# A change to a kernel

A Trainium2 kernel in raw Bass. Each change is traced through the code before it is run; then its result is given, and at the end why.

## The inputs

From the reference program:

~~~python
kernel_name = 'mk_xattn_ffn_d1_seqx_r4_17b2b6'
~~~

The reference program's inputs, by name, type and shape:

~~~text
x: float32 [1, 2048, 256]
ctx_1024: float32 [1, 1601, 256]
L0_xattn_w1: float32 [256, 1024]
L0_xattn_b1: float32 [1024]
L0_xattn_w2: float32 [1024, 256]
L0_xattn_b2: float32 [256]
L0_xattn_g1: float32 [256]
L0_xattn_beta1: float32 [256]
L0_xattn_g2: float32 [256]
L0_xattn_beta2: float32 [256]
L0_xattn_g3: float32 [256]
L0_xattn_beta3: float32 [256]
L0_ffn_wg: float32 [8, 256]
L0_ffn_w1: float32 [8, 512, 256]
L0_ffn_w3: float32 [8, 512, 256]
L0_ffn_w2: float32 [8, 256, 512]
~~~

## The kernel

This version passes the check below. Parts that the changes do not touch are left out, as marked.

~~~python
import numpy as np
import concourse.bass as bass
from concourse import mybir
from contextlib import ExitStack
F32, F16, U32, I32 = mybir.dt.float32, mybir.dt.float16, mybir.dt.uint32, mybir.dt.int32
ALU = mybir.AluOpType
ACT = mybir.ActivationFunctionType
X = mybir.AxisListType.X
P = 128
S, D = 2048, 256
L = 1601
DFF = 1024
NE, NI = 8, 512
TOP = 2
NT = S // P
# ... lines 16 to 20 left out
CH = 4 * P
TB = 4
NB = NT // TB
def full_tiles(blocks):
    return -(-(blocks * TB * TOP * P - NE * (P - 1)) // P)
PHASES = ((NB - 2, 0, full_tiles(NB - 2)),
# ... lines 27 to 35 left out
NJ = (TOP * S + NE * (P - 1)) // P
# ... lines 37 to 39 left out
RING, AHEAD, BEHIND = 4, 6, 3
SPARE = 4
def xattn_ffn_moe(nc, x, z, zT, w1, w2, wgT, we, b1, rows, out):
    with ExitStack() as ctx:
        def sb(name, shape, dt=F32):
            return ctx.enter_context(nc.sbuf_tensor(name, shape, dt))
        def sem(name):
            return ctx.enter_context(nc.semaphore(name))
# ... lines 48 to 63 left out
        vec = sb("vec", [P, 5, D])
# ... lines 65 to 81 left out
        xin = sb("xin", [P, 2, TB, D])
# ... lines 83 to 117 left out
        nrm = sb("nrm", [P, 2, D])
# ... lines 119 to 143 left out
        vals = sb("vals", [P, 3, NT, TOP], F16)
# ... lines 145 to 151 left out
        def inside(buf, at, shape, dt=F32):
            n = int(np.prod(shape[1:]))
            v = buf[:].rearrange("p a b -> p (a b)")[:, at:at + n].bitcast(dt)
            names = " ".join("abc"[:len(shape) - 1])
            return v.rearrange(f"p ({names}) -> p {names}", **{k: d for k, d in zip("abc", shape[1:])})
        lg = inside(u, 0, [P, TB, NE])
        top = inside(u, 32, [P, TB, 8])
        topi = inside(u, 64, [P, TB, 8], U32)
# ... lines 160 to 169 stand in the diff
        rgate = inside(qst, 5 * NJ, [P, NJ])
        differ = inside(qst, 6 * NJ, [P, NJ])
        before = inside(qst, 7 * NJ, [P, NJ], U32)
        tkey = inside(qst, 8 * NJ, [P, NJ])
        N2 = PHASES[2][2] - PHASES[2][1]
        padi = inside(qst, 9 * NJ, [P, 24])
        padded = inside(qst, 9 * NJ + 24, [P, N2])
        gf = inside(qst, 9 * NJ + 48, [P, TB, TOP])
        slotf = inside(qst, 9 * NJ + 56, [P, TB, TOP])
        sloti = inside(qst, 9 * NJ + 64, [P, TB, TOP], U32)
        rowi = inside(qst, 9 * NJ + 72, [P, TB, TOP], U32)
        bsum = inside(qst, 9 * NJ + 80, [P, NE])
        keys = inside(qst, 9 * NJ + 89, [P, NT, TOP])
        flat16 = qst[:].rearrange("p a b -> p (a b)").bitcast(F16)
        run = flat16[:, 18 * NJ + 242:18 * NJ + 242 + NB * NE].rearrange("p (j e) -> p j e", e=NE)
        places = flat16[:, 18 * NJ + 274:18 * NJ + 274 + NT * TOP].rearrange("p (t c) -> p t c", c=TOP)
# ... lines 186 to 197 left out
        ps = [ctx.enter_context(nc.psum_tensor(f"ps{n}", [P, CH], F32)) for n in range(8)]
        C_CH = -(-L // CH)
# ... lines 200 to 216 left out
        sm = {n: sem(n) for n in names}
# ... lines 218 to 252 left out
        def wait(eng, name, n):
            eng.wait_ge(sm[name], n)
# ... lines 255 to 268 left out
        def split_lo(dve, piece, g, q):
            dve.wait_ge(sm["st_hi"], g + 1)
            nc.vector.scalar_tensor_tensor(piece[3], piece[1](q), piece[4], piece[2], ALU.mult,
                                           ALU.subtract).then_inc(sm["st_lo"], 1)
# ... lines 273 to 320 left out
        def rest_lo(dve, m):
            piece = expert_piece(rest[m])
            wait(dve, "st_hi", G_FF + m + 1)
            nc.vector.scalar_tensor_tensor(piece[3], rest_place(m)[0], piece[4], piece[2], ALU.mult,
                                           ALU.subtract).then_inc(sm["st_lo"], 1)
# ... lines 326 to 330 left out
        AFTER = {5: 0, 9: 1, 13: 2, NT - 1: 3}
        AFTER_OF = {u: i for i, u in AFTER.items()}
        FIRST = {5: 0, 9: 1, 13: 2}
# ... lines 334 to 359 left out
        SELF_PIECES.update({s: 2 - s % 2 for s in range(25, 33)})
        SELF_PIECES.update({s: 1 for s in range(33, NG)})
        assert sum(SELF_PIECES.values()) == N_SELF
# ... lines 363 to 370 stand in the diff
        def q_cols(t):
            if t < 2:
                return psQ[t][:, P:P + D]
            return psT[0][:, :D] if t == 2 else psO[t % 2][:, D:]
        def psU(f):
            return ps[(f + 1) % 3]
        def spare(n):
            return 2 - 2 * (n % 2)
        def h_bank(j, half):
            return ps[3] if j < NB - 1 else ps[spare(H_AT) + half]
# ... lines 381 to 389 stand in the diff
        def last_bank(a):
            return ps[2 - 2 * ((NJ - 1) % 2) + a][:].bitcast(F16)[:, :CH]
        def x_bank(s):
            return psT[s % 2][:, D:].bitcast(F16)
        block = ctx.enter_context(nc.Block())
        def store_x1(sp, j):
            wait(sp, "n_x1", j + 1)
# ... lines 397 to 403 left out
        def _(sp):
            def load_x(b, name):
                sp.dma_start(xin[:, b % 2], x[b * TB * P:(b + 1) * TB * P, :].rearrange("(m p) d -> p m d", p=P)
# ... lines 407 to 416 left out
            sp.dma_start(vec[:].rearrange("p a d -> p (a d)"), rows[:5 * D].partition_broadcast(P)).then_inc(sm["vec_in"], 16)
# ... lines 418 to 425 left out
            def turn(t, p):
                a, b = TURNS[p]
                q = t % 2
                sp.wait_ge(sm["c_lo"], C_CH * t + (p + 1 if p < 2 else C_CH))
# ... lines 430 to 464 left out
            def act_turn(n):
# ... lines 466 to 468 left out
                wait(sp, "e_alo", n + 1)
# ... lines 470 to 474 left out
                rest_load(sp, m)
            store_x1(sp, 2)
            store_h(sp, 2)
# ... lines 478 to 484 stand in the diff
            wait(sp, "e_add0", 16 * ((NJ + 1) // 2))
            wait(sp, "e_add1", 16 * (NJ // 2))
        @block.gpsimd
        def _(pool):
# ... lines 489 to 511 left out
            def l0_vlo(b):
                wait(pool, "l0_vhi", b + 1)
                g.tensor_tensor(yvl[:, b * TB:(b + 1) * TB, :], y[:, b * TB:(b + 1) * TB, :],
                                yvh[:, b * TB:(b + 1) * TB, :D], ALU.subtract).then_inc(sm["l0_vlo"], 1)
# ... lines 516 to 537 left out
            def bc(row, n=TB):
                return vec[:, row, :].unsqueeze(1).broadcast_to([P, n, D])
# ... lines 540 to 542 left out
            def ln_affine(pre, i, q, row):
                pool.wait_ge(sm[pre + "rstd"], i + 1)
                g.tensor_scalar(nrm[:, q, :], u[:, q, :], mv[:, q, 0:1], rstd[:, q, :], ALU.subtract,
                                ALU.mult).then_inc(sm[pre + "nrm"], 1)
                pool.wait_ge(sm[pre + "nrm"], i + 1)
                g.tensor_tensor(nrm[:, q, :], nrm[:, q, :], vec[:, row, :], ALU.mult).then_inc(sm[pre + "gam"], 1)
                pool.wait_ge(sm[pre + "gam"], i + 1)
                g.tensor_tensor(y[:, i, :], nrm[:, q, :], vec[:, row + 1, :], ALU.add).then_inc(sm[pre + "y"], 1)
# ... lines 551 to 553 left out
            def s_affine(j):
                b = y[:, j * TB:(j + 1) * TB, :]
                wait(pool, "s_nrm", TB * (j + 1))
                g.tensor_tensor(b, b, bc(0), ALU.mult).then_inc(sm["s_gam"], 1)
                wait(pool, "s_gam", j + 1)
                g.tensor_tensor(b, b, bc(1), ALU.add).then_inc(sm["s_y"], 1)
# ... lines 560 to 570 left out
            wait(pool, "fill_out", 16 * 2 * SPARE)
            s_rstd(NB - 1)
            s_affine(NB - 1)
            def blk(j):
# ... lines 575 to 598 stand in the diff
                if j:
                    wait(pool, "r_logit", j)
                for m in range(TB):
                    g.tensor_scalar(h4[:, m, :], blk(j)[:, m, :], mv4[:, m, 0:1], rstd4[:, m:m + 1],
                                    ALU.subtract, ALU.mult).then_inc(sm["m_h"], 1)
            for i in range(NT):
                if i == 1:
                    wait(pool, "vec_in", 32)
                if i - 3 in FIRST and i != NT - 1:
                    h_norm(FIRST[i - 3])
# ... lines 609 to 622 stand in the diff
                return PHASES[p][0] * TB * P if p < 2 else S + SPARE * P
            def gather(n):
                if n >= RING:
                    wait(pool, "e_xtr", n - RING + 1)
                p = phase_of(n)
                wait(pool, "h_out", 16 * PHASES[p][0])
                wait(pool, "x1_out", 16 * min(NB - 1, PHASES[p][0]))
                wait(pool, "r_list", p + 1)
                g.indirect_dma_start(xg[:, n % RING, :], None, hrow[:rows_of(p), :],
                                     bass.IndirectOffsetOnAxis(ridx[:, n:n + 1], 0)).then_inc(sm[f"e_x{n % RING}"], 16)
            def add(n):
                p = phase_of(n)
                wait(pool, "x1_out", 16 * PHASES[p][0])
                if n in (1, 2) or n == PHASES[p][1] > 0:
                    wait(pool, f"e_add{1 - n % 2}", 16 * ((n - 1) // 2 + 1))
                elif n:
# ... lines 639 to 642 left out
                    g.tensor_tensor(gap[:, n:n + 1], expo[:, 0:1], expo[:, 0:1], ALU.mult)
                if 2 <= n < NJ - 1:
                    wait(pool, f"e_add{n % 2}", 16 * (n // 2))
# ... lines 646 to 661 stand in the diff
        def _(act_):
            a = nc.scalar
            def copy(o, i):
                return a.activation(o, i, ACT.Copy)
            def l0_his(b):
                for k in range(KD):
                    wait(act_, "l0_tr", KD * b + k + 1)
                    copy(yT[:, 0, k, b * TB:(b + 1) * TB, :],
                         ps[2 + k][:].rearrange("p (m t) -> p m t", m=TB)).then_inc(sm["l0_hi"], 1)
                copy(yvh[:, b * TB:(b + 1) * TB, :D], y[:, b * TB:(b + 1) * TB, :]).then_inc(sm["l0_vhi"], 1)
            def c_exps(t, c):
                q, w = t % 2, CW[c]
                act_.wait_ge(sm["c_bias"], t + 1)
                a.activation(row_cols(q, 0, c), ps[c][:, :w], ACT.Exp, bias=nbias[:, q, :], scale=SM)
                a.activation(ps[c][:, :w], ps[c][:, :w], ACT.Exp, bias=nbias[:, q, :], scale=SM,
# ... lines 677 to 680 left out
            def s_exps(s):
                w = width_of(GROUPS[s][1])
                wait(act_, "s_scores", s + 1)
                a.activation(p16[:, s % 4, 0, :w], ps[s % 2][:, :w], ACT.Exp, bias=shift[:], scale=SM).then_inc(sm["s_exp"], 1)
                a.activation(ps[s % 2][:, :w], ps[s % 2][:, :w], ACT.Exp, bias=shift[:], scale=SM).then_inc(sm["s_exp"], 1)
# ... lines 686 to 729 left out
            def h_copy(j, n):
                wait(act_, "h_tr", 2 * j + n + 1)
                copy(hT[:, 2 * n:2 * n + 2].rearrange("p m a k c -> p (m a k c)"),
                     h_bank(j, n)[:].bitcast(F16)).then_inc(sm["h_cp"], 1)
            def gates(j):
                wait(act_, "r_dl", j + 1)
                a.activation(ex[:], dl[:], ACT.Exp).then_inc(sm["r_exp"], 1)
            def rest_his(m):
                if m == 0:
                    act_.wait_ge(sm["c_scores"], C_CH * NT)
# ... lines 740 to 742 left out
            def ffn(u):
                j = UNITS[u][0]
                for f in range(KF):
                    relu(u, f)
                    if u in (1, 2) and f in (2, 3):
# ... lines 748 to 758 stand in the diff
            wait(act_, "b1_in", 16)
            for i in range(NT):
                if i not in AFTER:
# ... lines 762 to 766 left out
                else:
                    c_exps(i + 1, 0)
                    y_hi(u)
                    for c in range(1, C_CH):
# ... lines 771 to 774 left out
                        h_hi(u - 1)
                ffn(u)
                if not last:
# ... lines 778 to 784 stand in the diff
            def silu(n, q):
                act_.wait_ge(sm["e_up"], n + 1)
                a.activation(sil[:, q, :], ps[2 * q][:], ACT.Silu, scale=1.0 / WS).then_inc(sm["e_sil"], 1)
            def act_hi(n, s):
# ... lines 789 to 791 left out
                copy(arow[:, s, 0, :], ps[2 * (s % 2) + 1][:]).then_inc(sm["e_ahi"], 1)
# ... lines 793 to 795 left out
                    x_copy(n + 1, 1 - s % 2)
                act_hi(n, s)
            x_copy(0, 0)
# ... lines 799 to 804 stand in the diff
                    h_copy(NB - 1, 0)
                    h_copy(NB - 1, 1)
                x_copy(n + 1, 1 - n % 2)
                act_hi(n, n % RING)
                if n == H_AT - 1:
                    h_hi(NB - 1)
                if n == LOGITS_AT:
                    gates(NB - 1)
            for n in range(E_LOOP, NJ):
# ... lines 814 to 818 left out
        def _(pe):
# ... lines 820 to 848 left out
            def c_scores(t_, cs, first=False):
# ... lines 850 to 852 left out
                for c in cs:
                    if not first and t_ - 2 in FIRST:
# ... lines 855 to 857 left out
                        elif u:
                            wait(pe, "r_rk", u)
                            if u > 1:
                                wait(pe, "r_used", u - 1)
                    if first:
                        wait(pe, "s_lo", NG - 1 + c if c < 2 else 1)
                    else:
                        pe.wait_ge(sm["c_lo"], C_CH * (t_ - 1) + c + 1)
# ... lines 866 to 919 left out
            def c_pv(i):
# ... lines 921 to 927 left out
                if i - 1 in FIRST:
                    wait(pe, "n_u", TB * (FIRST[i - 1] + 1))
# ... lines 930 to 956 left out
            def up(u, f):
# ... lines 958 to 960 left out
                if u < 4 and f < 3:
                    pe.wait_ge(sm["c_lo"], C_CH * min(AFTER_OF[u] + 1, NT - 1) + (f + 1) % 3 + 1)
# ... lines 963 to 986 left out
            def h_trans(j, half):
                wait(pe, "m_hlo", j + 1)
                if j < NB - 1:
                    pe.wait_ge(sm["c_lo"], C_CH * min(AFTER_OF[j + 1] + 2, NT))
                if half and j < NB - 1:
                    wait(pe, "h_cp", 2 * j + 1)
                for m in range(2):
                    for a in range(2):
                        for k in range(KD):
                            c = (m * 2 * KD + a * KD + k) * P
                            r = t.transpose(h_bank(j, half)[:].bitcast(F16)[:, c:c + P],
                                            hs[:, 2 * half + m, a, k * P:(k + 1) * P], ident16[:])
                r.then_inc(sm["h_tr"], 1)
            def logits(j):
                wait(pe, "h_cp", 2 * (j + 1))
                for m in range(TB):
                    for k in range(KD):
                        r = mm3(lg_cols(j)[:, m * NE:(m + 1) * NE], lambda a: hT[:, m, a, k, :],
                                lambda b: wgs[:, b, k, :], k == 0, k == KD - 1)
                r.then_inc(sm["r_logit"], 1)
            def ranks(j):
                wait(pe, "consts", 23)
                wait(pe, "r_cho", j + 1)
                if j:
                    wait(pe, "r_run", j)
                for m in range(TB):
                    n = j * TB + m
                    o = rk_cols(j)[:, m * NE:(m + 1) * NE]
                    r = t.matmul(o, tri[:], cho[:, n, :], start=True, stop=n == 0)
                    for b in range(m):
                        r = t.matmul(o, ones[:], cho[:, j * TB + b, :], start=False, stop=j == 0 and b == m - 1)
                    if j:
                        r = t.matmul(o, ones[:], run[:, j - 1, :], start=False, stop=True)
                r.then_inc(sm["r_rank"], 1)
            def counts(p):
                wait(pe, "r_run", PHASES[p][0])
                t.matmul(count_cols(p), ones[:], run[:, PHASES[p][0] - 1, :], start=True,
                         stop=True).then_inc(sm["r_count"], 1)
            def make_lists(p):
                wait(pe, "r_made", p + 1)
                n = TB * TOP
                for k in range(pairs_of(p)):
                    r = t.matmul(list_cols(p), hot_rows(k // n)[:, k % n, :],
                                 spread(p)[:, k].rearrange("p a n -> p (a n)"),
                                 start=k == 0, stop=k == pairs_of(p) - 1)
                r.then_inc(sm["r_listed"], 1)
# ... lines 1033 to 1088 left out
            def e_ups(n, q):
                at = expert[n]
                pe.wait_ge(sm["e_xcp"], n + 1)
                if not (isinstance(n, int) and n < 2):
                    pe.wait_ge(sm["e_alo"], n - 1)
# ... lines 1094 to 1120 left out
            c_pv(NT - 1)
            up(3, 5)
            down(3, 2, i)
# ... lines 1124 to 1131 stand in the diff
            y_trans(4, i)
            down(3, 7, i)
# ... lines 1134 to 1170 stand in the diff
                if banks:
                    banks()
                e_ups(n, q)
                if between:
                    wait(pe, "e_alo", n)
# ... lines 1176 to 1180 left out
            def h_pair(j):
                h_trans(j, 0)
                h_trans(j, 1)
            def routed(j):
                ranks(j)
                counts(j - (NB - 3))
            def routing_read(j):
# ... lines 1188 to 1194 stand in the diff
                read[at] = lambda p=p: wait(pe, "r_list", p + 1)
            for n in range(2, E_LOOP):
                e_step(n, n % RING, True, work.get(n), read.get(n - 1))
            for n in range(E_LOOP, NJ):
                e_step(n, n % RING, n + 1 < NJ)
            def last_turn():
                for a, done in enumerate(("e_ahi", "e_alo")):
# ... lines 1202 to 1211 left out
        def _(dve):
            v = nc.vector
            links = [0]
            def link(ins):
                links[0] += 1
                ins.then_inc(sm["chain"], 1)
                dve.wait_ge(sm["chain"], links[0])
            def normalise(pre, src, q, i):
                dve.wait_ge(sm[pre + "rstd"], i + 1)
                v.tensor_scalar(nrm[:, q, :], src, mv[:, q, 0:1], rstd[:, q, :], ALU.subtract,
                                ALU.mult).then_inc(sm[pre + "nrm"], 1)
            def aggregate4(pre, b):
# ... lines 1224 to 1226 left out
                v.tensor_scalar(veps4[:], mv4[:, :, 1], EPS, None, ALU.add).then_inc(sm[pre + "var"], 1)
            def normalise4(pre, src, dst, b, done):
                wait(dve, pre + "rstd", b + 2 if pre == "l0_" else b + 1)
                for m in range(TB):
                    v.tensor_scalar(dst(m), src(m), mv4[:, m, 0:1], rstd4[:, m:m + 1], ALU.subtract,
                                    ALU.mult).then_inc(sm[done], 1)
# ... lines 1233 to 1242 left out
            def l0_los(b):
                for k in range(KD):
                    wait(dve, "l0_hi", KD * b + k + 1)
                    v.tensor_tensor(yT[:, 1, k, b * TB:(b + 1) * TB, :],
                                    ps[2 + k][:].rearrange("p (m t) -> p m t", m=TB),
                                    yT[:, 0, k, b * TB:(b + 1) * TB, :], ALU.subtract).then_inc(sm["l0_lo"], 1)
            def pair_stats(h):
# ... lines 1250 to 1256 left out
                v.tensor_scalar(veps4[:, 2 * h:2 * h + 2], mv4[:, 2 * h:2 * h + 2, 1], EPS, None,
                                ALU.add).then_inc(sm["l0_var"], 1)
            def pair_norm(h):
                wait(dve, "l0_rstd", h + 1)
                for m in (2 * h, 2 * h + 1):
                    v.tensor_scalar(y[:, m, :], y[:, m, :], mv4[:, m, 0:1], rstd4[:, m:m + 1], ALU.subtract,
                                    ALU.mult).then_inc(sm["l0_nrm"], 1)
# ... lines 1264 to 1269 left out
            def maxes(pre, q, c, w, scores):
                dve.wait_ge(sm[pre + "scores"], scores)
                v.tensor_reduce(cmax[:, q, c:c + 1], ps[c][:, :w], X, ALU.max).then_inc(sm[pre + "cmax"], 1)
            def bias(pre, q, n, i, count):
                dve.wait_ge(sm[pre + "cmax"], count)
                v.tensor_reduce(nmax[:, q, :], cmax[:, q, :n], X, ALU.max, negate=True).then_inc(sm[pre + "nmax"], 1)
                dve.wait_ge(sm[pre + "nmax"], i + 1)
                v.tensor_scalar(nbias[:, q, :], nmax[:, q, :], SM, None, ALU.mult).then_inc(sm[pre + "bias"], 1)
            def sums(pre, q, n, i, count):
                dve.wait_ge(sm[pre + "exp"], count)
                v.tensor_reduce(rsum[:, q, :], esum[:, q, :n], X, ALU.add).then_inc(sm[pre + "rsum"], 1)
                dve.wait_ge(sm[pre + "rsum"], i + 1)
                v.reciprocal(rinv[:, q, :], rsum[:, q, :]).then_inc(sm[pre + "rinv"], 1)
            def residual(pre, i, q):
                dve.wait_ge(sm[pre + "rinv"], i + 1)
                if i > 1:
                    dve.wait_ge(sm[pre + "nrm"], i - 1)
                dve.wait_ge(sm[pre + "pv"], i + 1)
                v.scalar_tensor_tensor(u[:, q, :], psO[q][:, :D], rinv[:, q, :], y[:, i, :], ALU.mult,
                                       ALU.add).then_inc(sm[pre + "u"], 1)
# ... lines 1290 to 1297 left out
            def row_var(pre, i, q):
                dve.wait_ge(sm[pre + "agg"], i + 1)
                v.tensor_scalar(veps[:, q, :], mv[:, q, 1:2], EPS, None, ALU.add).then_inc(sm[pre + "var"], 1)
# ... lines 1301 to 1306 left out
            def q_lo(t):
                dve.wait_ge(sm["c_qhi"], t + 1)
                v.tensor_tensor(qT[:, t % 2, 1, :, :], q_cols(t).rearrange("p (k t) -> p k t", k=KD),
                                qT[:, t % 2, 0, :, :], ALU.subtract).then_inc(sm["c_qlo"], 1)
# ... lines 1311 to 1316 left out
            def s_los(s):
                w = width_of(GROUPS[s][1])
                wait(dve, "s_exp", 2 * (s + 1))
                v.tensor_tensor(p16[:, s % 4, 1, :w], ps[s % 2][:, :w], p16[:, s % 4, 0, :w],
                                ALU.subtract).then_inc(sm["s_lo"], 1)
            def s_rows(j):
# ... lines 1323 to 1325 left out
                def add_to_y(m):
                    n = TB * j + m
                    wait(dve, "s_rinv", n + 1)
                    v.scalar_tensor_tensor(y[:, n, :], acc[m][:, :D], srinv[:, m:m + 1], y[:, n, :], ALU.mult,
                                           ALU.add).then_inc(sm["s_u"], 1)
# ... lines 1331 to 1338 left out
            def s_stats(j):
# ... lines 1340 to 1346 left out
                v.tensor_scalar(sveps[:], smv[:, :, 1], EPS, None, ALU.add).then_inc(sm["s_var"], 1)
            def s_norm(j):
                wait(dve, "s_rstd", j + 1)
                for m in range(TB):
                    v.tensor_scalar(y[:, TB * j + m, :], y[:, TB * j + m, :], smv[:, m, 0:1], srstd[:, m:m + 1],
                                    ALU.subtract, ALU.mult).then_inc(sm["s_nrm"], 1)
# ... lines 1353 to 1379 left out
            def c_los(t, c):
                q, w = t % 2, CW[c]
                dve.wait_ge(sm["c_exp"], C_CH * t + c + 1)
                v.tensor_tensor(row_cols(q, 1, c), ps[c][:, :w], row_cols(q, 0, c),
                                ALU.subtract).then_inc(sm["c_lo"], 1)
# ... lines 1385 to 1426 left out
            def y_lo(un):
                for k in range(KD):
                    wait(dve, "f_yhi", KD * un + k + 1)
                    v.tensor_tensor(ybT(un, 1, k)[:, cols(un)], psY(un, k), ybT(un, 0, k)[:, cols(un)],
                                    ALU.subtract).then_inc(sm["f_ylo"], 1)
            def hid_lo(un, f):
                n, w = un * KF + f, UNITS[un][2] * P
                wait(dve, "f_hi", n + 1)
                v.tensor_tensor(hidT[:, 1, n % 4, :w], psU(f)[:, :w], hidT[:, 0, n % 4, :w],
                                ALU.subtract).then_inc(sm["f_lo"], 1)
            def out_tile(j, m):
                n = j * TB + m
                wait(dve, "f_down", n + 1)
                wait(dve, "n_yb", j + 1)
                v.scalar_tensor_tensor(y[:, n, :], ps[4 + m][:, :D], 1.0 / WS, y[:, n, :],
                                       ALU.mult, ALU.add).then_inc(sm["n_u"], 1)
# ... lines 1443 to 1451 left out
            def blk(j, m):
                return y[:, j * TB + m, :]
# ... lines 1454 to 1458 left out
            def first_out(j):
                wait(dve, "n_rstd", j + 1)
                wait(dve, "n_cen", 1)
                wait(dve, "f_xb", j + 1)
# ... lines 1463 to 1465 left out
                r.then_inc(sm["n_x1"], 1)
            def x1_stats(j, m):
                wait(dve, "n_x1", j + 1)
                v.bn_stats(stat4[:, m, :], y[:, j * TB + m, :]).then_inc(sm["m_stat"], 1)
            def x1_aggr(j):
                wait(dve, "m_stat", TB * (j + 1))
                aggregate4("m_", j)
            def h_norm(j):
                if j:
                    wait(dve, "r_logit", j)
                normalise4("m_", lambda m: y[:, j * TB + m, :], lambda m: h4[:, m, :], j, "m_h")
            def h_lo(j):
                wait(dve, "m_hhi", j + 1)
                v.tensor_tensor(hs[:, :, 1, :], h4, hs[:, :, 0, :], ALU.subtract).then_inc(sm["m_hlo"], 1)
            def choose_read(j):
                wait(dve, "r_logit", j + 1)
                dve.wait_ge(sm["c_nrm"], AFTER_OF[min(j, 2) + 1] + 1)
                v.tensor_scalar(lg.rearrange("p m e -> p (m e)"), lg_cols(j), 1.0 / WS, None,
                                ALU.mult).then_inc(sm["r_lg"], 1)
            def choose(j):
                wait(dve, "r_lg", j + 1)
# ... lines 1487 to 1492 left out
                v.tensor_tensor(dl[:], top[:, :, 1], top[:, :, 0], ALU.subtract).then_inc(sm["r_dl"], 1)
# ... lines 1494 to 1498 left out
                v.tensor_tensor(cho[:, j * TB:(j + 1) * TB, :], oh[:, 0], oh[:, 1], ALU.add).then_inc(sm["r_cho"], 1)
                wait(dve, "r_cho", j + 1)
                link(v.tensor_reduce(bsum, cho[:, j * TB:(j + 1) * TB, :].rearrange("p m e -> p e m"), X, ALU.add))
                if j:
                    v.tensor_tensor(run[:, j, :], run[:, j - 1, :], bsum, ALU.add).then_inc(sm["r_run"], 1)
                else:
                    v.tensor_copy(run[:, j, :], bsum).then_inc(sm["r_run"], 1)
            def weigh(j):
                b = slice(j * TB, (j + 1) * TB)
                wait(dve, "r_exp", j + 1)
                link(v.tensor_scalar(den[:], ex[:], 1.0, 1.0 / GS, ALU.add, ALU.mult))
                link(v.reciprocal(gf[:, :, 0], den[:]))
                link(v.tensor_tensor(gf[:, :, 1], ex[:], gf[:, :, 0], ALU.mult))
                link(v.tensor_copy(vals[:, 1, b, :], gf))
                link(v.tensor_tensor(vals[:, 2, b, :], gf, vals[:, 1, b, :], ALU.subtract))
            def place_read(j):
                wait(dve, "r_rank", j + 1)
                if 0 < j < NB - 1:
                    wait(dve, "r_count", j)
                v.tensor_tensor(slot, rk_cols(j).rearrange("p (m e) -> p m e", m=TB),
# ... lines 1519 to 1532 stand in the diff
                dve.wait_ge(sm["c_pv"], NT - 1 if j < 2 else NT)
                link(v.tensor_tensor(hot_rows(j), iotaP[:].unsqueeze(1).broadcast_to([P, k, P]),
                                     places[:, b, :].rearrange("p t c -> p (t c)").unsqueeze(2).broadcast_to([P, k, P]),
                                     ALU.is_equal))
            def tiles_hot(p):
                _, n0, n1 = PHASES[p]
                k, n = pairs_of(p), n1 - n0
                dve.wait_ge(sm["c_pv"], NT)
                wait(dve, "r_tab", p + 1)
                link(v.tensor_tensor(hot_tiles(p), keys.rearrange("p t c -> p (t c)")[:, :k].unsqueeze(2).broadcast_to([P, k, n]),
                                     tkey[:, n0:n1].unsqueeze(1).broadcast_to([P, k, n]), ALU.is_equal))
            def spread_vals(p):
                _, n0, n1 = PHASES[p]
                k, n = pairs_of(p), n1 - n0
                for a in range(3):
                    r = v.tensor_tensor(spread(p)[:, :, a, :], hot_tiles(p),
                                        vals[:, a].rearrange("p t c -> p (t c)")[:, :k].unsqueeze(2).broadcast_to([P, k, n]),
                                        ALU.mult)
                r.then_inc(sm["r_made"], 1)
            def list_read(p):
                _, n0, n1 = PHASES[p]
                wait(dve, "r_listed", p + 1)
                o = list_cols(p).rearrange("p (a n) -> p a n", a=3)
                v.tensor_copy(rgate[:, n0:n1], o[:, 1, :])
                if p < 2:
                    link(v.tensor_scalar(ridx[:, n0:n1], o[:, 0, :], -1.0, None, ALU.add))
                else:
                    link(v.scalar_tensor_tensor(padded, o[:, 0, :], 0.0, padi[:, :n1 - n0], ALU.is_equal, ALU.mult))
                    link(v.scalar_tensor_tensor(ridx[:, n0:n1], o[:, 0, :], -1.0, padded, ALU.add, ALU.add))
                v.tensor_tensor(rgate[:, n0:n1], o[:, 2, :], rgate[:, n0:n1], ALU.add).then_inc(sm["r_list"], 1)
            def table_counts(p):
                wait(dve, "r_count", p + 1)
                if p < 2:
                    dve.wait_ge(sm["c_y"], 14 + 2 * p)
                cut = cuts if p == 2 else cutf
                v.tensor_tensor(used, count_cols(p).unsqueeze(2).broadcast_to([P, NE, NT]),
                                cut[:].unsqueeze(1).broadcast_to([P, NE, NT]), ALU.is_gt).then_inc(sm["r_used"], 1)
            def table_starts(p):
                _, n0, n1 = PHASES[p]
                nj, n = n1 - n0, NE - 1
                pa = past[:, :nj, :]
                wait(dve, "r_used", p + 1)
                link(v.tensor_reduce(ntile[:], used, X, ALU.add))
                if p:
                    link(v.tensor_tensor(rem[:], ntile[:], taken[:], ALU.subtract))
                else:
                    link(v.tensor_copy(rem[:], ntile[:]))
                link(v.tensor_tensor(upto, rem[:].unsqueeze(1).broadcast_to([P, NE, NE]), tri8[:], ALU.mult))
                link(v.tensor_reduce(icum[:], upto, X, ALU.add))
                link(v.tensor_tensor(pa, icum[:, :n].unsqueeze(1).broadcast_to([P, nj, n]),
                                     jot[:, :nj].unsqueeze(2).broadcast_to([P, nj, n]), ALU.is_le))
            def table(p):
                _, n0, n1 = PHASES[p]
                nj, n = n1 - n0, NE - 1
                pa, ju, at = past[:, :nj, :], jump[:, :nj, :], slice(n0, n1)
                link(v.tensor_scalar(skip[:], rem[:], -1.0, float(BL), ALU.mult, ALU.add))
                if p:
                    link(v.tensor_tensor(more[:, :n], taken[:, 1:], taken[:, :n], ALU.subtract))
                    link(v.tensor_tensor(skip[:, :n], skip[:, :n], more[:, :n], ALU.add))
                link(v.tensor_tensor(ju, pa, skip[:, :n].unsqueeze(1).broadcast_to([P, nj, n]), ALU.mult))
                v.tensor_reduce(tabf[:, 1, at], ju, X, ALU.add)
                link(v.tensor_reduce(tabf[:, 0, at], pa, X, ALU.add))
                v.tensor_scalar(tab[:, 0, at], tabf[:, 0, at], float(NP), None, ALU.mult)
                link(v.tensor_tensor(differ[:, n0 + 1:n1], tabf[:, 0, n0 + 1:n1], tabf[:, 0, n0:n1 - 1], ALU.not_equal))
                link(v.scalar_tensor_tensor(before[:, n0 + 1:n1], differ[:, n0 + 1:n1], 16.0, adds[:, n0:n1 - 1],
                                            ALU.mult, ALU.add))
                if p:
                    link(v.scalar_tensor_tensor(tkey[:, at], tabf[:, 1, at], taken[:, 0:1], jot[:, :nj], ALU.add, ALU.add))
                else:
                    link(v.tensor_tensor(tkey[:, at], tabf[:, 1, at], jot[:, :nj], ALU.add))
                v.tensor_scalar(tkey[:, at], tkey[:, at], float(P), None, ALU.mult).then_inc(sm["r_tab"], 1)
                if p < 2:
                    wait(dve, "r_tab", p + 1)
                    link(v.tensor_tensor(more[:], rem[:], icum[:], ALU.subtract))
                    link(v.tensor_scalar(more[:], more[:], float(nj), 0.0, ALU.add, ALU.max))
                    if p:
                        link(v.tensor_tensor(more[:], more[:], rem[:], ALU.min))
                        link(v.tensor_tensor(taken[:], taken[:], more[:], ALU.add))
                    else:
                        link(v.tensor_tensor(taken[:], more[:], rem[:], ALU.min))
            def routed(j):
                weigh(j)
                place(j)
            def moments(j):
                for m in range(TB):
                    out_stats(j, m)
                out_moments(j)
            for i in range(NT - 1):
# ... lines 1621 to 1624 left out
                un = AFTER[i]
# ... lines 1626 to 1638 left out
                hid_lo(un, 1)
                row_aggr("c_", i, q)
                row_var("c_", i, q)
                hid_lo(un, 2)
                for f in range(3, KF):
                    hid_lo(un, f)
                    split_chunk(split_lo, dve, un, f)
                    if un and f == 4:
                        choose_read(un - 1)
                        choose(un - 1)
                    if un and f == 6:
                        place_read(un - 1)
                        if un == 2:
                            table_counts(0)
                            table_starts(0)
# ... lines 1654 to 1661 stand in the diff
                c_max(i + 2, q, 2)
                c_max(i + 2, q, 3)
                c_bias(i + 2, q)
            i, q = NT - 1, (NT - 1) % 2
            rest_lo(dve, 0)
            for f in range(5):
# ... lines 1668 to 1703 stand in the diff
                                       ALU.mult).then_inc(sm["e_act"], 1)
            def act_lo(n, s):
                dve.wait_ge(sm["e_ahi"], n + 1)
                v.tensor_tensor(arow[:, s, 1, :], ps[2 * (s % 2) + 1][:], arow[:, s, 0, :],
                                ALU.subtract).then_inc(sm["e_alo"], 1)
            def weighted(n, s):
# ... lines 1710 to 1714 left out
                v.tensor_scalar(ys[:, s, :], psO[s % 2][:, :D], rgate[:, n:n + 1], 1.0 / (GS * WS),
                                ALU.mult, ALU.mult).then_inc(sm["e_y"], 1)
            def e_step(n, s):
                gated(n, s % 2)
# ... lines 1719 to 1731 stand in the diff
                    choose_read(j)
                if n == RANKS_AT:
                    place_read(j)
                    table_counts(2)
                if n in LISTS_AT:
                    list_read(LISTS_AT[n])
# ... lines 1738 to 1740 left out
                if n == LOGITS_AT:
                    choose(j)
                if n == RANKS_AT:
                    weigh(j)
# ... lines 1745 to 1769 stand in the diff
                e_step(n, n % RING)
            weighted(NJ - 3, (NJ - 3) % RING)
            wait(dve, "e_ltr", 2)
# ... lines 1773 to 1776 left out
def kernel(**inputs):
# ... lines 1778 to 1783 left out
    w13 = w13.reshape(NE, 2, KD, P, NI).transpose(0, 2, 1, 3, 4).reshape(NE, 2 * KD, P, CH)
# ... lines 1785 to 1804 left out
~~~

## The check

Each version is built for the chip and then run in the instruction-level simulator with its race detector on. The run must end, and the outputs must be finite and agree with the reference within bounds. A version can fail by a data race, a semaphore race, a deadlock, NaN or inf, wrong values, a read of memory that it has not written, or a refusal by the build. The simulator fills memory that was never written with NaN and refuses most reads of bytes that still belong to an earlier tile. The race detector takes semaphore waits and drains, with what follows from them, as order. Queue order serves between TensorE's matmuls and transposes, except in the row-tile case below; on another engine it does not order a compute instruction's write after an earlier compute instruction's read, whatever the distance. It also counts as data races, when nothing orders them, two engines on one PSUM bank and 32-partition quadrant, reads included; two matmuls from different row tiles of one tiling mode into one bank and quadrant; and two Pool instructions in which different Q7 cores both read or both write the same 16 partitions, the cores being counted from each operand's start partition. A wait on an engine's compute instruction covers its earlier compute instructions. Most reads of SBUF or PSUM bytes last written under another tensor's name are refused, padding included.

## Change 1, to the kernel above

~~~diff
--- before.py
+++ after.py
@@ -160,10 +160,10 @@
         oh = inside(u, 96, [P, TOP, TB, NE])
         slot = inside(u, 160, [P, TB, NE])
         prod = inside(u, 192, [P, TB, NE])
-        jump = inside(u, 224, [P, NJ, NE - 1])
+        jump = inside(u, D, [P, PHASES[2][2] - PHASES[2][1], NE - 1])
         used = inside(nrm, 0, [P, NE, NT])
         upto = inside(nrm, 128, [P, NE, NE])
-        past = inside(nrm, 192, [P, NJ, NE - 1])
+        past = inside(nrm, D, [P, PHASES[2][2] - PHASES[2][1], NE - 1])
         tabf = inside(qst, 0, [P, 2, NJ])
         tab = inside(qst, 2 * NJ, [P, 2, NJ], U32)
         ridx = inside(qst, 4 * NJ, [P, NJ], U32)
@@ -363,8 +363,8 @@
         def pieces_at(s):
             n = sum(SELF_PIECES[b] for b in SELF_PIECES if b < s)
             return range(n, n + SELF_PIECES.get(s, 0))
-        H_AT, LOGITS_AT, RANKS_AT = 7, 8, 9
-        LISTS_AT = {3: 1, RANKS_AT + 3: 2}
+        H_AT, LOGITS_AT, RANKS_AT = 8, 9, 10
+        LISTS_AT = {4: 1, RANKS_AT + 3: 2}
         E_LOOP = 14
         def psY(u, k):
             return (psO[k] if u == 4 else psT[k])[:, :UNITS[u][2] * P]
@@ -381,9 +381,11 @@
         def lg_cols(j):
             return ps[3][:, P:P + TB * NE] if j < NB - 1 else ps[spare(LOGITS_AT)][:, :TB * NE]
         def rk_cols(j):
-            return ps[3][:, P + TB * NE:P + 2 * TB * NE] if j < NB - 1 else ps[spare(RANKS_AT) + 1][:, :TB * NE]
+            if j < 2:
+                return ps[3][:, P + TB * NE:P + 2 * TB * NE]
+            return ps[spare(1 if j == 2 else RANKS_AT) + 1][:, :TB * NE]
         def count_cols(p):
-            return ps[3 if p < 2 else spare(RANKS_AT)][:, CH - NE:]
+            return ps[(3, spare(1), spare(RANKS_AT))[p]][:, CH - NE:]
         def list_cols(p):
             bank = ps[3] if p == 0 else ps[spare([n for n in LISTS_AT if LISTS_AT[n] == p][0])]
             return bank[:, :3 * (PHASES[p][2] - PHASES[p][1])]
@@ -478,7 +480,7 @@
             for n in range(NJ):
                 if n < NJ - 1:
                     act_turn(n)
-                if n == 2:
+                if n == 4:
                     store_x1(sp, NB - 1)
                 if n == H_AT:
                     store_h(sp, NB - 1)
@@ -575,24 +577,32 @@
                 return y[:, j * TB:(j + 1) * TB, :]
             def x_beta(j):
                 wait(pool, f"x2_in{j % 2}", 16 * (j // 2 + 1))
-                g.tensor_tensor(xin[:, j % 2], xin[:, j % 2], bc(1), ALU.add).then_inc(sm["f_xb"], 1)
+                for m in range(TB):
+                    r = g.tensor_tensor(xin[:, j % 2, m, :], xin[:, j % 2, m, :], vec[:, 1, :], ALU.add)
+                r.then_inc(sm["f_xb"], 1)
             def y_b2(j):
                 wait(pool, "f_ytr", j + 1 if j < 3 else len(UNITS))
-                g.tensor_tensor(blk(j), blk(j), bc(4), ALU.add).then_inc(sm["n_yb"], 1)
+                for m in range(TB):
+                    r = g.tensor_tensor(blk(j)[:, m, :], blk(j)[:, m, :], vec[:, 4, :], ALU.add)
+                r.then_inc(sm["n_yb"], 1)
             def rstd_of(pre, j):
                 wait(pool, pre + "var", j + 1)
                 g.tensor_tensor(rstd4[:], veps4[:], expo[:], ALU.pow).then_inc(sm[pre + "rstd"], 1)
-            def out_norm(j):
+            def out_scaled(j):
                 rstd_of("n_", j)
                 wait(pool, "n_rstd", j + 1)
                 for m in range(TB):
                     g.tensor_scalar(blk(j)[:, m, :], blk(j)[:, m, :], mv4[:, m, 0:1], rstd4[:, m:m + 1],
                                     ALU.subtract, ALU.mult).then_inc(sm["n_nrm"], 1)
-                wait(pool, "n_nrm", TB * (j + 1))
-                g.tensor_tensor(blk(j), blk(j), bc(0), ALU.mult).then_inc(sm["n_gam"], 1)
-                wait(pool, "n_gam", j + 1)
+            def out_ends(j):
+                for m in range(TB):
+                    wait(pool, "n_nrm", TB * j + m + 1)
+                    g.tensor_tensor(blk(j)[:, m, :], blk(j)[:, m, :], vec[:, 0, :], ALU.mult).then_inc(sm["n_gam"], 1)
                 wait(pool, "f_xb", j + 1)
-                g.tensor_tensor(blk(j), blk(j), xin[:, j % 2], ALU.add).then_inc(sm["n_x1"], 1)
+                for m in range(TB):
+                    wait(pool, "n_gam", TB * j + m + 1)
+                    r = g.tensor_tensor(blk(j)[:, m, :], blk(j)[:, m, :], xin[:, j % 2, m, :], ALU.add)
+                r.then_inc(sm["n_x1"], 1)
             def h_norm(j):
                 rstd_of("m_", j)
                 wait(pool, "m_rstd", j + 1)
@@ -609,14 +619,16 @@
                 ln_rstd("c_", i, i % 2)
                 ln_affine("c_", i, i % 2, 2)
                 if i - 1 in FIRST:
-                    out_norm(FIRST[i - 1])
+                    out_scaled(FIRST[i - 1])
+                    if i != NT - 2:
+                        out_ends(FIRST[i - 1])
                 if i in FIRST:
                     j = FIRST[i]
                     y_b2(j)
                     x_beta(j)
+            out_ends(2)
             y_b2(NB - 1)
-            h_norm(2)
-            x_beta(NB - 1)
+            rstd_of("m_", 2)
             def phase_of(n):
                 return [p for p, (_, n0, n1) in enumerate(PHASES) if n0 <= n < n1][0]
             def rows_of(p):
@@ -646,16 +658,19 @@
                 wait(pool, "e_y", n + 1)
                 g.indirect_dma_start(out[:rows_of(p), :], bass.IndirectOffsetOnAxis(ridx[:, n:n + 1], 0),
                                      ys[:, n % RING, :], None, compute_op=ALU.add).then_inc(sm[f"e_add{n % 2}"], 16)
-            for n in range(AHEAD - 1):
-                gather(n)
+            gather(0)
+            gather(1)
+            x_beta(NB - 1)
+            gather(2)
+            gather(3)
+            rstd_of("n_", NB - 1)
+            gather(4)
             for n in range(NJ):
                 if n + AHEAD - 1 < NJ:
                     gather(n + AHEAD - 1)
                 if n:
                     add(n - 1)
-                if n == 1:
-                    rstd_of("n_", NB - 1)
-                if n == 2:
+                if n == 3:
                     rstd_of("m_", NB - 1)
             add(NJ - 1)
         @block.scalar
@@ -748,11 +763,9 @@
                         h_copy(j - 1, f - 2)
                     if u in (1, 2) and f == 6:
                         gates(j - 1)
-                    if u == 4 and f in (4, 5):
-                        h_copy(2, f - 4)
                     if u < 3:
                         split_chunk(split_hi, act_, u, f)
-                    if u == 4 and f == 1:
+                    if u == 4 and f == 5:
                         h_hi(2)
                     if u > 2 and f in REST_AT[u]:
                         rest_his(REST_AT[u][f])
@@ -778,7 +791,8 @@
                     split_step(split_hi, act_, i + 1)
             y_hi(4)
             ffn(4)
-            gates(2)
+            h_copy(2, 0)
+            h_copy(2, 1)
             def x_copy(n, q):
                 act_.wait_ge(sm["e_xtr"], n + 1)
                 copy(xT[:, q, :, :].rearrange("p b c -> p (b c)"), x_bank(q)).then_inc(sm["e_xcp"], 1)
@@ -799,6 +813,7 @@
             x_copy(1, 1)
             silu(0, 0)
             act_hi(0, 0)
+            gates(2)
             for n in range(1, E_LOOP):
                 silu(n, n % 2)
                 if n == H_AT:
@@ -1124,8 +1139,6 @@
             up(3, 6)
             down(3, 3, i)
             up(3, 7)
-            pe.wait_ge(sm["c_lo"], C_CH * NT)
-            make_lists(0)
             down(3, 4, i)
             down(3, 5, i)
             down(3, 6, i)
@@ -1134,37 +1147,39 @@
             up(4, 0)
             up(4, 1)
             up(4, 2)
+            pe.wait_ge(sm["c_lo"], C_CH * NT)
+            make_lists(0)
             down(4, 0, i)
             up(4, 3)
             down(4, 1, i)
             up(4, 4)
-            wait(pe, "r_list", 1)
-            h_trans(2, 0)
             down(4, 2, i)
             up(4, 5)
-            h_trans(2, 1)
             down(4, 3, i)
             up(4, 6)
-            logits(2)
             down(4, 4, i)
             up(4, 7)
             wait(pe, "n_u", NT - 2)
             x_trans(0, 0)
             x_trans(1, 1)
             down(4, 5, i)
+            wait(pe, "r_list", 1)
+            h_trans(2, 0)
             down(4, 6, i)
-            ranks(2)
-            counts(1)
+            h_trans(2, 1)
             down(4, 7, i)
+            logits(2)
             wait(pe, "r_tab", 1)
             expert_of(0)
             wait(pe, "f_lo", KF * len(UNITS))
             wait(pe, "st_lo", G_FF + len(rest))
             e_ups(0, 0)
-            wait(pe, "r_rk", NB - 1)
-            wait(pe, "r_used", 2)
+            wait(pe, "r_lg", NB - 1)
             e_ups(1, 1)
             x_trans(2, 2)
+            wait(pe, "e_alo", 1)
+            ranks(2)
+            counts(1)
             wait(pe, "n_u", NT)
             def e_step(n, s, nxt=True, between=None, banks=None):
                 q = s % 2
@@ -1188,7 +1203,7 @@
                 wait(pe, "r_rk", j + 1)
                 wait(pe, "r_used", j - (NB - 3) + 1)
             work = {H_AT: lambda: h_pair(NB - 1), LOGITS_AT: lambda: logits(NB - 1), RANKS_AT: lambda: routed(NB - 1)}
-            read = {H_AT: lambda: wait(pe, "h_cp", 2 * NB), LOGITS_AT: lambda: wait(pe, "r_lg", NB),
+            read = {1: lambda: routing_read(2), H_AT: lambda: wait(pe, "h_cp", 2 * NB), LOGITS_AT: lambda: wait(pe, "r_lg", NB),
                     RANKS_AT: lambda: routing_read(NB - 1)}
             for at, p in LISTS_AT.items():
                 work[at] = lambda p=p: make_lists(p)
@@ -1519,14 +1534,13 @@
                                 ebase[:].unsqueeze(1).broadcast_to([P, TB, NE]), ALU.add).then_inc(sm["r_rk"], 1)
             def place(j):
                 wait(dve, "r_rk", j + 1)
-                for c in range(TOP):
-                    link(v.tensor_tensor(prod, slot, oh[:, c], ALU.mult))
-                    link(v.tensor_reduce(slotf[:, :, c], prod, X, ALU.add))
                 b = slice(j * TB, (j + 1) * TB)
+                link(v.tensor_tensor(oh, oh, slot.unsqueeze(1).broadcast_to([P, TOP, TB, NE]), ALU.mult))
+                link(v.tensor_reduce(slotf.rearrange("p m c -> p c m"), oh, X, ALU.add))
                 link(v.tensor_copy(sloti, slotf))
                 link(v.tensor_scalar(rowi, sloti, P - 1, None, ALU.bitwise_and))
-                link(v.tensor_copy(places[:, b, :], rowi))
-                link(v.tensor_tensor(keys[:, b, :], slotf, places[:, b, :], ALU.subtract))
+                v.tensor_copy(places[:, b, :], rowi)
+                link(v.tensor_tensor(keys[:, b, :], sloti, rowi, ALU.subtract))
             def rows_hot(j):
                 b = slice(j * TB, (j + 1) * TB)
                 k = TB * TOP
@@ -1654,8 +1668,6 @@
                 if un:
                     routed(un - 1)
                 c_max(i + 2, q, 0)
-                if un == 2:
-                    table(0)
                 c_max(i + 2, q, 1)
                 for m in range(TB):
                     out_tile(un, m)
@@ -1668,36 +1680,40 @@
                 hid_lo(3, f)
                 if f in REST_AT[3]:
                     rest_lo(dve, REST_AT[3][f])
-            rows_hot(0)
-            rows_hot(1)
+            table(0)
             for f in ROWS:
                 f("c_", i, q)
-            tiles_hot(0)
-            spread_vals(0)
+            rows_hot(0)
             for f in range(5, KF):
                 hid_lo(3, f)
                 if f in REST_AT[3] and f < KF - 1:
                     rest_lo(dve, REST_AT[3][f])
-            for m in range(TB):
-                x1_stats(2, m)
-            x1_aggr(2)
             y_lo(4)
             rest_lo(dve, REST_AT[3][KF - 1])
-            list_read(0)
-            for m in range(2):
-                out_tile(NB - 1, m)
+            rows_hot(1)
+            tiles_hot(0)
+            spread_vals(0)
             for f in range(KF):
                 hid_lo(4, f)
+                if f == 0:
+                    list_read(0)
                 if f == 2:
+                    for m in range(TB):
+                        x1_stats(2, m)
+                    x1_aggr(2)
+                if f == 3:
+                    for m in range(2):
+                        out_tile(NB - 1, m)
+                if f == 4:
+                    h_norm(2)
+                if f == 5:
                     h_lo(2)
                 if f in REST_AT[4]:
                     rest_lo(dve, REST_AT[4][f])
+            for m in range(2, TB):
+                out_tile(NB - 1, m)
             choose_read(2)
             choose(2)
-            place_read(2)
-            table_counts(1)
-            for m in range(2, TB):
-                out_tile(NB - 1, m)
             def gated(n, q):
                 dve.wait_ge(sm["e_sil"], n + 1)
                 v.scalar_tensor_tensor(ps[2 * q + 1][:], ps[2 * q + 1][:], 1.0 / WS, sil[:, q, :], ALU.mult,
@@ -1719,13 +1735,14 @@
                 weighted(n - BEHIND, (n - BEHIND) % RING)
                 act_lo(n, s)
             j = NB - 1
-            routed(2)
             gated(0, 0)
             act_lo(0, 0)
-            table_starts(1)
+            moments(j)
             gated(1, 1)
+            place_read(2)
+            table_counts(1)
             act_lo(1, 1)
-            table(1)
+            routed(2)
             for n in range(2, E_LOOP):
                 gated(n, n % 2)
                 if n == LOGITS_AT:
@@ -1745,25 +1762,27 @@
                     place(j)
                     rows_hot(j)
                 if n == 2:
+                    table_starts(1)
+                    table(1)
+                if n == 3:
                     rows_hot(2)
                     tiles_hot(1)
                     spread_vals(1)
-                if n == 3:
-                    moments(j)
+                if n == 4:
                     centre(j)
-                if n == 4:
                     first_out(j)
+                if n == 5:
                     for m in range(TB):
                         x1_stats(j, m)
                     x1_aggr(j)
-                if n == 5:
+                if n == 6:
                     h_norm(j)
                 if n == H_AT - 1:
                     h_lo(j)
                 if n == RANKS_AT + 1:
                     table_starts(2)
+                    table(2)
                 if n == RANKS_AT + 2:
-                    table(2)
                     tiles_hot(2)
                     spread_vals(2)
             for n in range(E_LOOP, NJ):
~~~

### Trace

1. The hunks in order.
 - `jump`, `past`: moved to column D of `u`, `nrm`, with the middle dimension cut to phase 2's tile count.
 - Constants: `H_AT, LOGITS_AT, RANKS_AT` 7,8,9 → 8,9,10; `LISTS_AT` {3:1,12:2} → {4:1,13:2}; `E_LOOP` stays 14.
 - `rk_cols(2)`, `count_cols(1)`: ps[3] → the `spare(1)` pair.
 - SP: `store_x1(NB-1)` at n 4.
 - Pool: per-row ops in `x_beta`, `y_b2`; `out_norm` split, `n_gam` now 4 per block; `h_norm(2)` becomes `rstd_of("m_", 2)`; the gather prologue carries `x_beta` and the `n_` rstd.
 - ACT: `h_hi(2)` at f 5, `h_copy(2,*)` after `ffn(4)`, `gates(2)` after `act_hi(0,0)`.
 - PE: `make_lists(0)`, `h_trans(2)`, `logits(2)`, `ranks(2)`, `counts(1)` later; `read[1]` added.
 - DVE: `place` rewritten; `table(0)`, `rows_hot`, `h_norm(2)`, `moments(3)`, `table_starts(1)` and others moved.

2. Sizes. `full_tiles(2)` = ceil(1032/128) = 9, `full_tiles(3)` = ceil(2056/128) = 17, NJ = 5112//128 = 39. Phases are 0..9, 9..17, 17..39, so the new middle dimension is 22. 256 + 22*7 = 410, below 512. The slices `[:, :nj]` take 9, 8 and 22. In bounds.

3. Does `past` survive from `table_starts(0)` (i=13) to `table(0)` (i=15)? It lies in nrm[:,1]. Pool's row 13 writes nrm[:,1], but `table_counts(0)` waits `c_y` 14, after row 13's last op. Row 14 uses nrm[:,0]. Row 15 uses nrm[:,1] only after its variance, which `ROWS` produces after `table(0)`. `jump` is in u[:,1], whose row-13 reader is finished by `c_y` 14 and whose next writer is row 15's residual, behind linked reads. Closed. `lg`, `oh`, `slot` stay below column 224, apart from both.

4. `place`. `oh` [P,2,4,8] times `slot` broadcast on dim 1 has three free dims, and the reduce over e gives [P,2,4] into `slotf` viewed c-major: the old values. The `places` copy is not linked, but the linked op after it on DVE covers it. `sloti - rowi` is integer below 2^24, where the Trainium skill's VectorE page says its fp32 arithmetic is exact. Closed.

5. Pool rows. `out_scaled(j)` raises `n_nrm` to 4(j+1) and `out_ends` waits 4j+m+1. `n_gam` is raised once per row and waited per row, with the same base 4j. For j=2 `out_ends` runs after row 15's affine; `n_x1` 3 follows. The printed waits on `n_gam` all agree with the new count. `x_beta` and `y_b2` signal on the fourth op, which covers the first three.

6. `h_norm(2)` on DVE. It waits `r_logit` 2 and `m_rstd` 3; `m_rstd` 3 needs `m_var` 3 from `x1_aggr(2)` at f 2, which needs `n_x1` 3 from Pool. No cycle: Pool's `y_b2(3)` needs only `f_ytr` 5, raised before up(4,0). `m_h` goes from 8 to 12, and DVE's increments come after `r_logit` 2, itself after Pool's eight. `moments(3)` rewrites `mv4` after `h_lo(2)` waited `m_hhi` 3, so the reads are covered.

7. ps[3] around unit 4. `make_lists(0)` waits `c_lo` 64 and `r_made` 1; DVE reaches `spread_vals(0)` without any up(4,*). `list_read(0)` at f 0 needs only ups already issued. `h_trans(2,0)` waits `r_list` 1; `h_trans(2,1)` waits `h_cp` 5, from ACT after `ffn(4)`, whose up(4,7) is issued earlier. `logits(2)` waits `h_cp` 6. `e_ups(1,1)` on ps[2], ps[3] follows `r_lg` 3. Closed.

8. `ranks(2)` → ps[1], `counts(1)` → ps[0], after `e_alo` 1. DVE reads them between `gated(1,1)` and `act_lo(1,1)`. PE step 2 gets `read.get(1)`, so `routing_read(2)` waits `r_rk` 3 and `r_used` 2 before writing ps[0], ps[1]. Closed.

9. Lists at 4. `spare(4)` = 2, so `list_cols(1)` is ps[2]. `spread_vals(1)` is at DVE n 3, `make_lists(1)` at PE step 4, `list_read(1)` at DVE n 4. `read[4]` waits `r_list` 2 and reaches `e_step(5)`, which is the next to write ps[2]. Closed.

10. H 8: h banks ps[2], ps[3]; `read[8]` guards step 9. Logits 9: ps[0]; `read[9]` guards step 10. Ranks 10: ps[3] and ps[2]; `read[10]` guards step 11. All these steps lie within `range(2, E_LOOP)`.

11. Lists at 13. `spare(13)` = 0, so `list_cols(2)` is ps[0][:, :66]. PE step 13 runs `make_lists(2)` after `e_alo` 13. DVE at n 13 runs `gated(13)`, then `list_read(2)`, reading ps[0]. Who guards the next write of ps[0]? `read[13]` holds `wait(pe, "r_list", 3)`. It is used only by `e_step(n, ..., read.get(n - 1))` for n in `range(2, E_LOOP)`, n at most 13, so the last entry taken is `read[12]`, which is not set. Step 14 comes from `for n in range(E_LOOP, NJ): e_step(n, n % RING, n + 1 < NJ)`, with `banks` None. With the old {12: 2}, `read[12]` reached step 13.

12. Does another wait cover it? `e_ups(14, 0)` writes pair ps[0], ps[1] (`silu` reads `ps[2 * q]`, q = 0). Its printed waits are `e_xcp` 15 and `e_alo` 13.
 - `e_alo` 13 is `act_lo(12)`, in DVE's step 12, before `list_read(2)`.
 - `e_xcp` 15 is ACT's `x_copy(14, 0)`, issued after `silu(13)` on `e_xtr` 15; neither follows DVE's list read.
 - `r_list` 3 is waited by Pool's gather(17), whose tile serves step 17.
 - `act_lo(13)`, which would follow the read, is `e_alo` 14, not required before `e_ups(14)`.
 - The rest of `e_step` and `e_ups` is left out; by `BEHIND` = 3 the weighting at DVE n 12 is tile 9, again before the read.
 So nothing printed orders DVE's reads of ps[0] before TensorE's writes of ps[0]. The Trainium skill's PSUM page states that a TensorE write and a VectorE read in one bank and quadrant must be kept apart by a semaphore.

13. Remaining: `store_x1(3)` at SP n 4 waits `n_x1` 4 from `first_out(3)` at DVE n 4, which needs `n_rstd` 4 (Pool, before gather(4)) and `f_xb` 4 (after gather(1)). `rstd_of("m_", 3)` at Pool n 3 follows add(2), fed by weighting tile 2 at DVE n 5; DVE needs it at n 6. No deadlock.

14. Weighing. The moves into the early steps close. The fault is the list of phase 2 shifted to step 13, the last step of the PE loop that takes guards, so its `r_list` 3 wait is dropped and `e_ups(14)` may overwrite ps[0] during `list_read(2)`. The absent order exists on every schedule, and the race detector should report it before values are compared. Forecast: a data race on PSUM bank 0.

Verdict before the run: it fails with a data race (chance of passing: 6 in 100).

### Result

The version failed with a data race.

~~~text
PsumBankConflict: PSUM bank conflict (core 0): PE WRITE(ps0) and the earlier DVE READ(ps0) both use PSUM bank 0, partitions 0-31, and nothing orders them: the earlier instruction is DVE instruction #912 and engine PE is only synchronized with DVE instructions through #907.
Prior Instruction I-13467 : DVE TensorTensor wait:S[chain]>=115 out=[dt.float32@qst_set+212:[[512, 128], [1, 22]]] in=[dt.float32@ps0_set+44:[[512, 128], [1, 22]], dt.float32@qst_set+212:[[512, 128], [1, 22]]] op=AluOpType.add  update:S[r_list]++1
Current Instruction I-7808 :  PE Matmult out=[dt.float32@ps0_set:[[512, 128], [1, 512]]] in=[dt.float16@arena_set:R[PE_tmp_7806][[49152, 128], [1, 512]], dt.float16@probT_set+4096:[[8192, 128], [1, 128]]] start_tensor_calc=True stop_tensor_calc=False tile_size=(128, 128) tile_position=(0, 0) 
~~~

## Trying a fix

Step 11 found it: the DVE read raising `r_list` on ps0+44, 22 wide, is `list_read(2)`; the PE write is the start of `e_ups(14, 0)`, with DVE ordered only through #907, before #912. Step 14 must receive `read[13]`; passing it there leaves `E_LOOP` alone.

~~~diff
--- before.py
+++ after.py
@@ -1212,5 +1212,5 @@
                 e_step(n, n % RING, True, work.get(n), read.get(n - 1))
             for n in range(E_LOOP, NJ):
-                e_step(n, n % RING, n + 1 < NJ)
+                e_step(n, n % RING, n + 1 < NJ, banks=read.get(n - 1))
             def last_turn():
                 for a, done in enumerate(("e_ahi", "e_alo")):
~~~

At n 14 `banks()` now waits `r_list` 3 before `e_ups`, after all of DVE's reads of ps[0]; later steps find no entry. No cycle: `list_read(2)` needs `gated(13, 1)` and the lists of PE step 13, both earlier than this wait. No count or space changes. The remaining risk is a fault after step 14 or wrong values, both hidden until now; the early steps have already run under the detector. Chance of passing: 88 in 100.

The patched version passed the check.

The run confirms that `read[13]` reaching step 14 orders the pair, and that no later fault shows in the simulator; the patched version was not run on a chip. The patch cures the fault. It holds TensorE at step 14 until `list_read(2)` has read ps[0], and takes back no part of the change. A guarded range that takes in step 14 would be another place to mend. No hunk was tested alone.

## Why change 1 failed

The deciding rule is in the stated check: two engines on one PSUM bank and 32-partition quadrant need an order, reads included. The Trainium skill's PSUM page makes it a chip rule too: overlapping accesses raise `PSUM_COLLISION` and can return wrong data. Whether these two overlap on a chip was not tested. Before the change the list stood at step 12, and `read[12]` reached step 13, the last guarded step.

The trace in hindsight. The forecast was right. Step 11 decided it, and step 12 then showed that neither `e_alo` 13 nor `e_xcp` 15 covers the list read.

Step 12 notes that the rest of `e_step` and `e_ups` is left out; the message settles that nothing there orders the pair. Step 6 takes `f_ytr` 5 from `len(UNITS)`, whose definition is left out.

The patched version passes with only the tail call of PE's `e_step` altered, so the simulator reports no fault in what steps 2 to 10 and 13 closed.

To carry over. When a change moves work to a later step of a software-pipelined loop, and its guard is fetched one step later through a lookup such as `read.get(n - 1)`, check that the following step still takes that guard, whichever loop it stands in, or that another wait orders the pair.
